# A change to a kernel

A Trainium2 kernel in raw Bass. Each change is traced through the code before it is run; then its result is given, and at the end why.

## The inputs

From the reference program:

~~~python
kernel_name = 'mk_seq_preln_d2_jaxref_r4_cd4da0'
~~~

The reference program's inputs, by name, type and shape:

~~~text
L0_attn_x: float32 [8, 1024, 256]
L0_attn_w_qkv: float32 [768, 256]
L0_attn_w_o: float32 [256, 256]
L0_attn_ln1_g: float32 [256]
L0_attn_ln1_b: float32 [256]
L0_attn_ln2_g: float32 [256]
L0_attn_ln2_b: float32 [256]
L0_attn_mlp_w1: float32 [1024, 256]
L0_attn_mlp_b1: float32 [1024]
L0_attn_mlp_w2: float32 [256, 1024]
L0_attn_mlp_b2: float32 [256]
L0_ffn_W_r: float32 [256, 256]
L0_ffn_W_k: float32 [256, 256]
L0_ffn_W_v: float32 [256, 256]
L0_ffn_mu_r: float32 [256]
L0_ffn_mu_k: float32 [256]
L1_attn_in_proj_w: float32 [1024, 256]
L1_attn_conv_w: float32 [512, 1, 4]
L1_attn_x_proj_w: float32 [96, 512]
L1_attn_dt_proj_w: float32 [512, 64]
L1_attn_dt_proj_b: float32 [512]
L1_attn_A_log: float32 [512, 16]
L1_attn_D: float32 [512]
L1_attn_out_proj_w: float32 [256, 512]
L1_ffn_Wr: float32 [256, 8]
L1_ffn_br: float32 [8]
L1_ffn_W1: float32 [8, 256, 1024]
L1_ffn_b1: float32 [8, 1024]
L1_ffn_W2: float32 [8, 1024, 256]
L1_ffn_b2: float32 [8, 256]
~~~

## The kernel

This version passes the check below. Parts that the changes do not touch are left out, as marked.

~~~python
from contextlib import ExitStack
import concourse.bass as bass
from concourse import mybir
ALU = mybir.AluOpType
ACT = mybir.ActivationFunctionType
AX = mybir.AxisListType
F32 = mybir.dt.float32
BF16 = mybir.dt.bfloat16
U32 = mybir.dt.uint32
P = 128
CREDIT = 4
class Sem:
    def __init__(self, nc, ctx, name, per=1, step=1):
        self.sem = ctx.enter_context(nc.semaphore(name))
        self.per, self.step = per, step
    def at(self, i, k=1):
        return self.sem, (CREDIT + i * self.per + k) * self.step
# ... lines 18 to 31 stand in the diff
}
ATT0 = 7
AFTER = ATT0 + 32 + LAG + 1
def uses_of(stage, step):
# ... lines 36 to 63 left out
    if stage == "middle":
# ... lines 65 to 68 left out
        if step < 12:
            return [(f"c{step - 8}", (0, 1, 6, 7)[step - 8])]
        if step == 12:
            return [("low", 2)]
        if step < 17:
# ... lines 74 to 85 stand in the diff
    if stage == "route":
        return [("pick", 4)]
    if stage == "expert":
        g, m = divmod(step, 10)
        return [(f"e{g}.{m}", 4 + m % 2)]
    return []
def weave(long, short, long_cost, short_cost):
    flat = [[(s, i, k) for s, i in run for k in range(len(STEPS[s]))] for run in (long, short)]
    order, spent, at = [], [0.0, 0.0], 0
# ... lines 95 to 116 left out
def build_block_stack(nc, d):
    BATCH, SEQ, D = d["x"].shape
    KD = D // P
    GT = 4
    G = GT * P
    GROUPS = SEQ // G
    HEADS, HD = 16, 16
    WINDOW = 128
    FF = d["mlp_w1T"].shape[1]
    KF = FF // P
    ED = d["out_wT"].shape[0]
    KE = ED // P
    NS = d["A_log"].shape[1]
    RANK = d["dt_wT"].shape[0]
    TAPS = d["conv_w"].shape[1]
    EXPERTS, _, MFF = d["W1"].shape
    KM = MFF // P
    EPS = 1e-5
# ... lines 135 to 144 stand in the diff
    for stage, i, step in order:
        for name, bank in uses_of(stage, step):
            uses[stage, i, name] = Use(bank, counted[bank], signalled[bank])
            counted[bank] += 1
            signalled[bank] += not (stage == "scan" and name[0] == "y")
    with ExitStack() as ctx:
        def sb(name, shape, dt=F32):
            return ctx.enter_context(nc.sbuf_tensor(name, shape, dt))
        banks = [ctx.enter_context(nc.psum_tensor(f"bank{i}", [P, 512], F32)) for i in range(8)]
        filled = [ctx.enter_context(nc.semaphore(f"filled{i}")) for i in range(8)]
        drained = [ctx.enter_context(nc.semaphore(f"drained{i}")) for i in range(8)]
        def free(u):
            return drained[u.bank], CREDIT + u.n
        def full(u):
            return filled[u.bank], CREDIT + u.f + 1
        def gone(u):
            return drained[u.bank], CREDIT + u.n + 1
# ... lines 162 to 170 left out
        w_dt = sb("w_dt", [RANK, ED])
        w_out = sb("w_out", [P, KE, D])
        w_route = sb("w_route", [P, KD, EXPERTS])
        b_route = sb("b_route", [1, EXPERTS])
# ... lines 175 to 181 stand in the diff
        band_first = sb("band_first", [P, 2, P])
        ones_row = sb("ones_row", [1, P])
        power = sb("power", [P, GT])
        col = {}
# ... lines 186 to 192 left out
        y = sb("y", [P, GT, D])
        z = sb("z", [P, GT, D])
        ao = z[:, :, :].rearrange("p t c -> p (t c)").rearrange("p (r a k t) -> p r a k t", r=2, a=2, k=KD)
        x1 = sb("x1", [P, GROUPS, GT, D])
# ... lines 197 to 203 stand in the diff
        rden_wide = sb("rden_wide", [P, D])
        aT = sb("aT", [P, KD, G])
# ... lines 206 to 212 left out
        diff = region_f[:, 4 * G:6 * G].rearrange("p (k t) -> p k t", k=KD)
        xp_tail = sb("xp_tail", [P, KE, TAPS - 1])
        zs = sb("zs", [P, KE, G])
        xc = sb("xc", [P, KE, G])
# ... lines 217 to 229 stand in the diff
        mean = sb("mean", [P, KD])
        scores = sb("scores", [1, 8])
        top = sb("top", [1, 8])
# ... lines 233 to 243 stand in the diff
        def sem(name, per=1, step=1):
            s = Sem(nc, ctx, name, per, step)
# ... lines 246 to 253 stand in the diff
        class Norm:
            def __init__(self, name, per):
                self.stats = sb(f"stats_{name}", [P, GT, 6])
                self.mean_var = sb(f"mean_var_{name}", [P, GT, 2])
# ... lines 258 to 276 left out
        tail_ready = sem("tail_ready")
        sp_in = sem("sp_in", 4)
# ... lines 279 to 292 stand in the diff
        pick_ready = sem("pick_ready")
        x_view = d["x"].rearrange("b (g t p) c -> (b g) p t c", g=GROUPS, p=P)
        out_view = d["out"].rearrange("b (g t p) c -> (b g) p t c", g=GROUPS, p=P)
        def flat(ap):
            return ap.rearrange("p t c -> p (t c)")
# ... lines 298 to 304 stand in the diff
                return probT[:, slot, :]
            if slot < 4:
                return x1[:, g, 2 * (slot - 2):2 * (slot - 2) + 2, :].rearrange("p t c -> p (t c)")
            return nT[:, slot - 4, 1:1 + G]
        def pe_transposes(e, src, u0, u1):
            for c, use in enumerate((u0, u1)):
                e.wait_ge(*free(use))
                for t in range(GT):
                    ins = e.transpose(banks[use.bank][:, t * P:(t + 1) * P], src[:, t, c * P:(c + 1) * P], ident[:, :])
                ins.then_inc(filled[use.bank], 1)
        def pe_product_T(e, use, lhsT, rhs, parts, rows=P):
            e.wait_ge(*free(use))
            for n in range(parts):
                ins = e.matmul(banks[use.bank][0:rows, :], lhsT(n), rhs(n), start=(n == 0), stop=(n == parts - 1))
            ins.then_inc(filled[use.bank], 1)
        def pe_product_rows(e, use, n, srcT, weight, parts, bias=None):
            e.wait_ge(*free(use))
# ... lines 322 to 332 left out
        def pe_front(e, i):
            g = i % GROUPS
            def use(name):
                return uses["front", i, name]
            def scores_of(n):
# ... lines 338 to 340 left out
                rows = slice(32 * q, 32 * q + 32)
# ... lines 342 to 349 left out
                ins.then_inc(filled[at.bank], 1)
            def turn(n):
                at = use(f"p{n}")
                e.wait_ge(*free(at))
# ... lines 354 to 358 left out
                ins.then_inc(filled[at.bank], 1)
            def values_of(last):
# ... lines 361 to 363 left out
                if k == 0:
                    e.wait_ge(*free(at))
                e.wait_ge(*gone(use(f"p{last}")))
                for m, (par, half) in enumerate(((0, 0), (0, 1), (1, 0), (1, 1))):
# ... lines 368 to 374 stand in the diff
                if p == PAIRS - 1:
                    e.wait_ge(*rden_wide_ready.at(i, c + 1))
# ... lines 377 to 379 left out
                    ins.then_inc(filled[at.bank], 1)
# ... lines 381 to 446 left out
        def pe_middle(e, i):
            def use(name):
                return uses["middle", i, name]
# ... lines 450 to 467 left out
            e.wait_ge(*gone(use("low")))
            for m in range(KE):
                pe_product_T(e, use(f"dt{m}"), lambda n: w_dt[:, m * P:(m + 1) * P], lambda n: dbc[0:RANK, :], 1)
                yield
# ... lines 472 to 507 stand in the diff
            yield
            yield
# ... lines 510 to 512 left out
        def pe_route(e, b):
            at = uses["route", b, "pick"]
            e.wait_ge(*mean_ready.at(b))
            e.wait_ge(*free(at))
            for k in range(KD):
                e.matmul(banks[at.bank][0:1, 0:EXPERTS], mean[:, k:k + 1], w_route[:, k, :], start=(k == 0), stop=False)
            e.matmul(banks[at.bank][0:1, 0:EXPERTS], ones_row[:, 0:1], b_route[:, :],
                     start=False, stop=True).then_inc(filled[at.bank], 1)
# ... lines 521 to 536 left out
        def act_transposed(e, pair, out, func=ACT.Copy, scale=None, bias=None):
# ... lines 538 to 546 left out
        def act_front(e, i):
            g = i % GROUPS
            def use(name):
                return uses["front", i, name]
# ... lines 551 to 611 left out
            for m in range(KD):
                at = use(f"rk{m}")
                e.wait_ge(*full(at))
                e.activation(aT[:, m, :], banks[at.bank][:, :], ACT.Relu).then_inc(drained[at.bank], 1)
            yield
            for n in range(GT // 2):
                at = use(f"rr{n}")
                e.wait_ge(*full(at))
                e.activation(tiles(z, n), banks[at.bank][:, :], ACT.Tanh, scale=0.5).then_inc(drained[at.bank], 1)
# ... lines 621 to 626 left out
        def act_middle(e, i):
            def use(name):
# ... lines 629 to 635 stand in the diff
                e.activation(zs[:, m, :], banks[at.bank][:, :], ACT.Silu).then_inc(drained[at.bank], 1)
                yield
            for m in range(KE):
                at = use(f"c{m}")
                e.wait_ge(*full(at))
                e.activation(xc[:, m, :], banks[at.bank][:, :], ACT.Silu).then_inc(drained[at.bank], 1)
# ... lines 642 to 649 stand in the diff
            e.wait_ge(*sp_in.at(i, 4))
            e.activation(delta[:, :, :], delta[:, :, :], ACT.Exp).then_inc(sp_exp.sem, 1)
            e.wait_ge(*sp_exp.at(i))
            for m in range(KE):
                e.activation(delta[:, m, :], delta[:, m, :], ACT.Ln, bias=1.0).then_inc(sp_ln.sem, 1)
            yield
# ... lines 656 to 683 stand in the diff
            g = i % GROUPS
            yield from range(4)
            if i > 1:
                e.wait_ge(*mean_sum.at(i // 2 - 1))
            for c in range(KD):
                at = uses["back", i, f"t5.{c}"]
                e.wait_ge(*full(at))
                e.activation(y4T[:, c, g * G:(g + 1) * G], banks[at.bank][:, :], ACT.Copy,
                             accum_out=sums[:, g, c:c + 1]).then_inc(drained[at.bank], 1)
# ... lines 693 to 695 left out
        def act_expert(e, b):
            e.wait_ge(*w_picked.at(b, 4))
            for g in range(GROUPS):
                for m in range(KM):
                    at = uses["expert", b, f"e{g}.{m}"]
                    e.wait_ge(*full(at))
                    e.activation(hT[:, m, :], banks[at.bank][:, :], ACT.Relu,
                                 bias=e_b1[:, m:m + 1]).then_inc(drained[at.bank], 1)
# ... lines 704 to 720 left out
        def dve_head(e, i):
# ... lines 722 to 731 left out
            if i:
                e.wait_ge(*full(uses["front", i - 1, "t4.1"]))
            if i > 1:
                e.wait_ge(*full(uses["back", i - 2, "t5.1"]))
            dve_apply(e, ln_h, i, 1, y, z)
            yield
        def dve_front(e, i):
            g = i % GROUPS
            def use(name):
                return uses["front", i, name]
# ... lines 742 to 745 left out
            for m in range(KD):
                at = use(f"k{m}")
                e.wait_ge(*full(at))
                e.tensor_copy(kT[:, m, WINDOW:WINDOW + G], banks[at.bank][:, :]).then_inc(drained[at.bank], 1)
                yield
            for n in range(GT // 2):
                at = use(f"v{n}")
# ... lines 753 to 759 stand in the diff
            for n in range(32 + LAG + 1):
                if n and n % PAIRS == 0 and n <= 32:
                    c = n // PAIRS - 1
# ... lines 763 to 766 left out
                if n < 32:
                    c, p = divmod(n, PAIRS)
                    at = use(f"s{n}")
                    e.wait_ge(*full(at))
                    if n >= RING:
                        e.wait_ge(*full(use(f"p{n - RING}")))
# ... lines 773 to 824 left out
            for n in range(GT // 2):
                at = use(f"rv{n}")
                e.wait_ge(*full(at))
                e.wait_ge(*gone(use(f"rr{n}")))
                e.scalar_tensor_tensor(out=tiles(z, n), in0=tiles(z, n), scalar=1.0, in1=banks[at.bank][:, :],
                                       op0=ALU.add, op1=ALU.mult).then_inc(drained[at.bank], 1)
            for n in range(GT // 2):
                xs = tiles(x1[:, g, :, :], n)
                e.wait_ge(*gone(use(f"rv{n}")))
                e.scalar_tensor_tensor(out=xs, in0=tiles(z, n), scalar=0.5, in1=xs,
                                       op0=ALU.mult, op1=ALU.add).then_inc(x2_ready.sem, 1)
# ... lines 836 to 842 left out
        def dve_middle(e, i):
            g = i % GROUPS
# ... lines 845 to 851 stand in the diff
                e.wait_ge(*tail_ready.at(i // 2))
                ins = e.tensor_copy(xpT[:, :, 0:TAPS - 1], xp_tail[:, :, :])
            ins.then_inc(xp_ready.sem, 1)
            for m in range(KE):
                at = use(f"x{m}")
                e.wait_ge(*full(at))
                e.tensor_copy(xpT[:, m, TAPS - 1:TAPS - 1 + G], banks[at.bank][:, :]).then_inc(drained[at.bank], 1)
                yield
            yield from range(9)
            for m in range(KE):
                at = use(f"dt{m}")
                e.wait_ge(*full(at))
                if i:
                    e.wait_ge(*full(uses["back", i - 1, "w1"]))
                e.tensor_scalar(delta[:, m, :], banks[at.bank][:, :], col["dt_b"][:, m:m + 1], 40.0,
                                ALU.add, ALU.min).then_inc(sp_in.sem, 1)
                yield
            yield
            for m in range(KE):
                at = use(f"dt{m}")
                e.wait_ge(*sp_ln.at(i, m + 1))
                e.scalar_tensor_tensor(out=delta[:, m, :], in0=banks[at.bank][:, :], scalar=col["dt_b"][:, m:m + 1],
                                       in1=delta[:, m, :], op0=ALU.add, op1=ALU.max).then_inc(drained[at.bank], 1)
            for m in range(KE):
                e.wait_ge(*gone(use(f"dt{m}")))
# ... lines 877 to 945 stand in the diff
            if i > 1:
                e.wait_ge(*out_stored.at(i // 2 - 1, 2))
            for n in range(GT // 2):
                at = uses["back", i, f"w{n}"]
                e.wait_ge(*full(at))
                e.tensor_tensor(tiles(x3[:, g, :, :], n), banks[at.bank][:, :], tiles(x1[:, g, :, :], n),
                                ALU.add).then_inc(drained[at.bank], 1)
# ... lines 953 to 957 left out
            e.wait_ge(*full(uses["front", min(i + 1, 2 * BATCH - 1), "t4.1"]))
# ... lines 959 to 978 left out
        def dve_expert(e, b):
            for g in range(GROUPS):
                yield from range(KM)
                for n in range(GT // 2):
# ... lines 983 to 985 left out
                    e.tensor_tensor(xs, banks[at.bank][:, :], xs, ALU.add).then_inc(drained[at.bank], 1)
                    yield
        def pool_rstd(e, ln, i, k):
            e.wait_ge(*ln.stat.at(i, 2 * k + 2))
            e.wait_ge(*ln.out.at(i, k))
            e.tensor_scalar(ln.rstd[:, :], ln.mean_var[:, :, 1], EPS, None, ALU.add).then_inc(ln.power.sem, 1)
# ... lines 992 to 1000 left out
        def pool_front(e, i):
            g = i % GROUPS
            def use(name):
                return uses["front", i, name]
# ... lines 1005 to 1014 stand in the diff
                if n > LAG and (n - LAG - 1) % PAIRS == PAIRS - 1:
                    c = (n - LAG - 1) // PAIRS
                    e.wait_ge(*gone(use(f"a{c}")))
                    e.tensor_tensor(aT[:, :, c * P:(c + 1) * P], ao[:, c % 2, 0, :, :], ao[:, c % 2, 1, :, :],
                                    ALU.mult).then_inc(aT_ready.sem, 1)
                if n and n % PAIRS == 0 and n <= 32:
                    c = n // PAIRS - 1
                    e.wait_ge(*rden_ready.at(i, c + 1))
                    if c:
                        e.wait_ge(*full(use(f"a{c - 1}")))
# ... lines 1025 to 1031 left out
            e.tensor_tensor(x1[:, g, :, :], x_in[:, :, :], y[:, :, :], ALU.add).then_inc(base_sum.sem, 1)
# ... lines 1033 to 1042 left out
            e.tensor_tensor(diff, nT[:, :, 1:1 + G], nT[:, :, 0:G], ALU.subtract).then_inc(diff_ready.sem, 1)
            yield
            for m in range(KD):
                e.wait_ge(*gone(use(f"rk{m}")))
                e.tensor_tensor(aT[:, m, :], aT[:, m, :], aT[:, m, :], ALU.mult).then_inc(k_sq.sem, 1)
# ... lines 1048 to 1054 left out
        def pool_middle(e, i):
            yield from range(11)
            if i % 2 == 0:
                for m in range(KE):
                    e.wait_ge(*gone(uses["middle", i, f"x{m}"]))
# ... lines 1060 to 1087 stand in the diff
            yield
            yield
            pool_rstd(e, ln_b, i, 0)
# ... lines 1091 to 1099 left out
        def sp_front(e, i):
            yield from range(AFTER + 2)
            if i + 1 < 2 * BATCH:
# ... lines 1103 to 1130 stand in the diff
        def sp_route(e, b):
            e.wait_ge(*pick_ready.at(b))
            pick = e.value_load(top_i[0:1, 0:1], min_val=0, max_val=EXPERTS - 1)
            e.wait_ge(*full(uses["front", min(2 * b + 2, 2 * BATCH - 1), "t4.1"]))
# ... lines 1135 to 1140 left out
            e.dma_start(e_b1[:, :], d["b1"][bass.ds(pick, 1)].rearrange("e p k -> (e p) k")).then_inc(w_picked.sem, 16)
            e.dma_start(e_b2[:, :], d["b2"][bass.ds(pick, 1)]).then_inc(w_picked.sem, 16)
# ... lines 1143 to 1157 left out
        WEIGHTS = (
# ... lines 1159 to 1165 left out
            (w_dt[:, :], d["dt_wT"]),
            (w_out[:, :, :], d["out_wT"].rearrange("(k p) n -> p k n", p=P)),
# ... lines 1168 to 1174 stand in the diff
        def run(e, head, front, middle, scan, back, route, expert):
            stages = {"head": head, "front": front, "middle": middle, "scan": scan, "back": back,
# ... lines 1177 to 1182 left out
            for (stage, i), rest in begun.items():
                assert next(rest, "end") == "end", (stage, i)
        def constants(e):
# ... lines 1186 to 1193 stand in the diff
            for s in sems:
                e.sem_inc(s.sem, CREDIT * s.step)
            for n in range(8):
                e.sem_inc(filled[n], CREDIT)
                e.sem_inc(drained[n], CREDIT)
# ... lines 1199 to 1204 stand in the diff
        @block.gpsimd
# ... lines 1206 to 1212 stand in the diff
            e.wait_ge(s_chain, 3)
            e.affine_select(out=ident[:, :], in_=ident[:, :], compare_op=ALU.not_equal, fill=1.0, base=0,
# ... lines 1215 to 1226 left out
        def _(e):
            e.memset(col["own"], 0.0).then_inc(s_dve, 1)
# ... lines 1229 to 1238 left out
            e.wait_ge(s_w, 16 * len(WEIGHTS))
            e.wait_ge(s_pool, 1)
# ... lines 1241 to 1255 stand in the diff
        def _(e):
            constants(e)
# ... lines 1258 to 1295 left out
~~~

## The check

Each version is built for the chip and then run in the instruction-level simulator with its race detector on. The run must end, and the outputs must be finite and agree with the reference within bounds. A version can fail by a data race, a semaphore race, a deadlock, NaN or inf, wrong values, a read of memory that it has not written, or a refusal by the build. The simulator fills memory that was never written with NaN and refuses most reads of bytes that still belong to an earlier tile.

## Change 1, to the kernel above

~~~diff
--- before.py
+++ after.py
@@ -18,14 +18,17 @@
 class Use:
     def __init__(self, bank, n, f):
         self.bank, self.n, self.f = bank, n, f
-ATT, LAG, RING, SUM_AT = 2.2, 2, 4, 3
+ATT, LAG, RING = 2.2, 2, 4
 QUAD = 4
+AHEAD, SUM_AT, GATE_AT = 4, 3, 4
+TILES = 64
+VECTOR_TILE = 3
 STEPS = {
     "head": [3] * 4,
     "front": [4] + [1] * 4 + [1.5] * 2 + [ATT] * (32 + LAG + 1)
     + [3, 3, 3, 4, 4, 4, 3.5, 3.5, 3, 4, 10, 2, 2, 3, 3, 3, 3],
     "middle": [1.7] * 8 + [3.4] * 4 + [4] + [1] * 4 + [4, 4],
-    "scan": [1.5] * (64 + 1 + SUM_AT),
+    "scan": [1.5] * (TILES + GATE_AT),
     "back": [3.5, 3.5, 3, 3, 3],
     "route": [10],
     "expert": ([1.7] * 8 + [7] * 2) * 2,
@@ -74,12 +77,13 @@
             return [(f"dt{step - 13}", (3, 0, 1, 6)[step - 13])]
         return []
     if stage == "scan":
-        out = [("b0", 4), ("b1", 5)] if step == 0 else []
-        if step % 2 == 0 and 0 < step < 64 and step // 2 + 1 < 32:
-            out.append((f"b{step // 2 + 1}", 4 + (step // 2 + 1) % 2))
-        if step >= 4 and step % 4 == SUM_AT and (step - SUM_AT) // 2 % 16 == 2:
-            half = (step - SUM_AT) // 32
-            out += [(f"y{half}.0", 6), (f"y{half}.1", 7)]
+        out = [("c", 7), ("b", 7)] if step == 0 else []
+        if step == 0:
+            out += [("d0", 4), ("d1", 5)]
+        elif step + 1 < TILES:
+            out.append((f"d{step + 1}", 4 + (step + 1) % 2))
+        if step >= 3 + SUM_AT and (step - 3 - SUM_AT) % 16 == 0 and step < TILES:
+            out.append((f"y{(step - 3 - SUM_AT) // 16}", 6))
         return out
     if stage == "back":
         return {0: [("w0", 4)], 1: [("w1", 5)], 4: [("t5.0", 4), ("t5.1", 5)]}.get(step, [])
@@ -135,10 +139,8 @@
     MASKED = -1e30
     QSCALE = float(HD) ** -0.5
     PAIRS = HEADS // 2
-    H = G // 2
-    CB = 4
-    STEPS_S = 4 * NS
-    assert WINDOW == P and SEQ % G == 0 and HD == 16 and GROUPS == 2 and STEPS_S == 64
+    EL = P // NS
+    assert WINDOW == P and SEQ % G == 0 and HD == 16 and GROUPS == 2 and ED // EL == TILES and KE * 16 == TILES
     order = schedule(BATCH)
     counted, signalled = [0] * 8, [0] * 8
     uses = {}
@@ -175,7 +177,10 @@
         vecs = sb("vecs", [P, 64])
         conv_w = sb("conv_w", [P, KE, TAPS])
         conv_diag = sb("conv_diag", [P, KE, TAPS, P])
-        a_neg = sb("a_neg", [P, KE, NS])
+        a_rep = sb("a_rep", [P, TILES])
+        pick_b = sb("pick_b", [RANK + 2 * NS, 2, NS, EL])
+        own_row = sb("own_row", [P, EL])
+        sum_n = sb("sum_n", [P, 4, 32])
         b2_rows = sb("b2_rows", [P, D])
         ident = sb("ident", [P, P])
         band = sb("band", [P, 2, P])
@@ -197,7 +202,7 @@
         nT = sb("nT", [P, KD, 1 + G])
         last_n = sb("last_n", [P, KD, 1])
         kT = sb("kT", [P, KD, WINDOW + G])
-        v_pad = sb("v_pad", [P, 1 + GT, PAIRS, 2, 2, HD])
+        v_pad = sb("v_pad", [P, 1 + GT, PAIRS, 3, HD])
         neg_max = sb("neg_max", [P, 2, HEADS])
         den = sb("den", [P, 2, HEADS])
         rden = sb("rden", [P, HEADS])
@@ -217,13 +222,13 @@
         dbc = sb("dbc", [RANK + 2 * NS, G])
         delta = sb("delta", [P, KE, G])
         u = sb("u", [P, KE, G])
-        state = sb("state", [P, NS, KE])
-        region_s = sb("region_s", [P, 4 * KE * H])
-        bx = region_s[:, 0:2 * KE * H].rearrange("p (r e t) -> p r e t", r=2, e=KE)
-        hc = region_s[:, 2 * KE * H:4 * KE * H].rearrange("p (r e t) -> p r e t", r=2, e=KE)
+        state = sb("state", [P, TILES])
+        region_s = sb("region_s", [P, 8 * G])
         xpT = region_s[:, 0:KE * (TAPS - 1 + G)].rearrange("p (e t) -> p e t", e=KE)
-        c_rows = sb("c_rows", [P, 2, CB, H])
-        decay = sb("decay", [P, RING, 2, H])
+        d_rows = sb("d_rows", [P, 6, G])
+        D_RING, U_RING = 6, 12
+        b_rows = sb("b_rows", [P, G])
+        c_rows = sb("c_rows", [P, G])
         x3 = sb("x3", [P, GROUPS, GT, D])
         y4T = sb("y4T", [P, KD, SEQ])
         sums = sb("sums", [P, GROUPS, KD])
@@ -233,11 +238,13 @@
         top_i = sb("top_i", [1, 8], U32)
         e_b1 = sb("e_b1", [P, KM])
         e_b2 = sb("e_b2", [1, D])
-        c_dram = nc.dram_tensor("c_rows_dram", (NS, G), F32, kind="Internal").ap()
+        delta_dram = nc.dram_tensor("delta_dram", (2, ED, G), F32, kind="Internal").ap()
+        u_dram = nc.dram_tensor("u_dram", (2, ED, G), F32, kind="Internal").ap()
         s_w = ctx.enter_context(nc.semaphore("weights_landed"))
         s_pool = ctx.enter_context(nc.semaphore("gpsimd_constants"))
         s_diag = ctx.enter_context(nc.semaphore("conv_diag_built"))
-        s_act = ctx.enter_context(nc.semaphore("a_neg_built"))
+        s_a = ctx.enter_context(nc.semaphore("a_log_landed"))
+        s_act = ctx.enter_context(nc.semaphore("a_rep_built"))
         s_chain = ctx.enter_context(nc.semaphore("constants_step"))
         s_dve = ctx.enter_context(nc.semaphore("vector_constants"))
         sems = []
@@ -246,8 +253,10 @@
             sems.append(s)
             return s
         x_landed = sem("x_landed", 1, 16)
-        c_stored = sem("c_stored", 1, 16)
-        c_landed = [sem(f"c_landed{n}", 4, 16) for n in range(2)]
+        d_stored = [sem(f"delta_stored{m}", 1, 16) for m in range(KE)]
+        u_stored = [sem(f"u_stored{m}", 1, 16) for m in range(KE)]
+        d_landed = [sem(f"delta_landed{n}", 0, 16) for n in range(D_RING)]
+        u_landed = [sem(f"u_landed{n}", 0, 16) for n in range(U_RING)]
         w_picked = sem("w_picked", 4, 16)
         w_back = sem("w_back", 2, 16)
         out_stored = sem("out_stored", 2, 16)
@@ -279,14 +288,13 @@
         sp_exp = sem("sp_exp")
         sp_ln = sem("sp_ln", 4)
         u_ready = sem("u_ready", 4)
-        bx_ready = sem("bx_ready", 32)
-        h_used = sem("h_used", 64)
-        decay_ready = sem("decay_ready", 64)
-        h_ready = sem("h_ready", 64)
-        hc_ready = sem("hc_ready", 32)
-        hc_used = sem("hc_used", 32)
-        state_ready = sem("state_ready", 48)
-        yg_ready = sem("yg_ready", 2)
+        bc_ready = sem("bc_ready")
+        bx_ready = sem("bx_ready", TILES - TILES // 4)
+        bx_own = sem("bx_own", TILES // 4)
+        hc_ready = sem("hc_ready", TILES)
+        summed = sem("summed", TILES // 4)
+        state_ready = sem("state_ready", TILES)
+        yg_ready = sem("yg_ready", KE)
         mean_sum = sem("mean_sum")
         mean_ready = sem("mean_ready")
         max_ready = sem("max_ready")
@@ -298,7 +306,27 @@
         def tiles(t, n):
             return flat(t[:, 2 * n:2 * n + 2, :])
         def states_kept(i, k):
-            return state_ready.sem, CREDIT + (i // 2) * 96 + (64 if i % 2 else 0) + (min(k, 32) if i % 2 else k)
+            return state_ready.sem, CREDIT + (i // 2) * TILES + (TILES if i % 2 else k)
+        def landed(sems_of_slots, i, k):
+            n = i * TILES + k
+            s = sems_of_slots[n % len(sems_of_slots)]
+            return s.sem, (CREDIT + n // len(sems_of_slots) + 1) * 16
+        def rows_of(i, k):
+            slot = (i * TILES + k) % U_RING
+            return region_s[:, slot * G:(slot + 1) * G] if slot < 8 else u[:, slot - 8, :]
+        def delta_of(i, k):
+            return d_rows[:, (i * TILES + k) % D_RING, :]
+        def place(k):
+            m, j = divmod(k, 16)
+            r, q = divmod(j, 4)
+            return m, q, r
+        def block_of(k):
+            m, q, r = place(k)
+            return 16 * m + 4 * q + r
+        def bx_done(i, k):
+            if k % 4 == VECTOR_TILE:
+                return bx_own.at(i, k // 4 + 1)
+            return bx_ready.at(i, k - k // 4 + 1)
         def turned(g, n):
             slot = n % TURNED
             if slot < 2:
@@ -368,7 +396,7 @@
                     for q in range(QUAD):
                         n = last - QUAD + 1 + q
                         ins = e.matmul(banks[at.bank][32 * q:32 * q + 32, k * P:(k + 1) * P],
-                                       v_pad[:, c + half, QUAD * k + q, par, :, :].rearrange("p b d -> p (b d)"),
+                                       v_pad[:, c + half, QUAD * k + q, par:par + 2, :].rearrange("p b d -> p (b d)"),
                                        turned(g, n)[:, (2 * par + half) * P:(2 * par + half + 1) * P],
                                        start=(m == 0), stop=(m == 3), skip_group_check=True)
                 ins.then_inc(values_done.sem, 1)
@@ -472,36 +500,34 @@
             yield
             yield
         def pe_scan(e, i):
-            def rows_b(r):
-                half, n = divmod(r, NS)
-                at = uses["scan", i, f"b{r}"]
-                pick = ident[0:RANK + 2 * NS, RANK + n:RANK + n + 1].broadcast_to([RANK + 2 * NS, P])
+            def use(name):
+                return uses["scan", i, name]
+            def rows_bc(name, j):
+                at = use(name)
                 e.wait_ge(*free(at))
-                e.matmul(banks[at.bank][:, 0:H], pick, dbc[:, half * H:(half + 1) * H],
+                e.matmul(banks[at.bank][:, :], pick_b[:, j, :, :].rearrange("k n e -> k (n e)"), dbc[:, :],
                          start=True, stop=True).then_inc(filled[at.bank], 1)
-            def sum_pair(half, n):
-                pairs = half * 8 + n // 2 + 1
-                e.wait_ge(*hc_ready.at(i, 2 * pairs))
-                for part in range(2):
-                    at = uses["scan", i, f"y{half}.{part}"]
-                    if n == 1:
-                        e.wait_ge(*free(at))
-                    e.matmul(banks[at.bank][:, :], ident[:, :], flat(hc[:, n // 2 % 2, 2 * part:2 * part + 2, :]),
-                             start=(n == 1), stop=(n == NS - 1)).then_inc(hc_used.sem, 1)
+            def sums(b):
+                m, _, r = place(4 * b)
+                at = use(f"y{m}")
+                if r == 0:
+                    e.wait_ge(*free(at))
+                e.wait_ge(*hc_ready.at(i, 4 * b + 4))
+                for q in range(4):
+                    ins = e.matmul(banks[at.bank][32 * q:32 * q + 32, :], sum_n[:, r, :], rows_of(i, 4 * b + q),
+                                   start=(r == 0), stop=(r == 3), skip_group_check=True)
+                ins.then_inc(summed.sem, 1)
             e.wait_ge(*gone(uses["middle", i, "low"]))
-            rows_b(0)
-            rows_b(1)
+            rows_bc("c", 1)
+            rows_bc("b", 0)
             for k in range(len(STEPS["scan"])):
-                if k < 64 and k % 2 == 0 and k and k // 2 + 1 < 2 * NS:
-                    rows_b(k // 2 + 1)
-                if k >= 4 and k % 4 == SUM_AT:
-                    pair = (k - SUM_AT) // 4 - 1
-                    sum_pair(pair // 8, 2 * (pair % 8) + 1)
+                if k >= 3 + SUM_AT and (k - 3 - SUM_AT) % 4 == 0 and k - SUM_AT < TILES:
+                    sums((k - 3 - SUM_AT) // 4)
                 yield
         def pe_back(e, i):
             def use(name):
                 return uses["back", i, name]
-            e.wait_ge(*yg_ready.at(i, 2))
+            e.wait_ge(*yg_ready.at(i, KE))
             for n in range(GT // 2):
                 pe_product_rows(e, use(f"w{n}"), n, lambda k, t: delta[:, k, t], lambda k: w_out[:, k, :], KE)
                 yield
@@ -629,7 +655,7 @@
                 return uses["middle", i, name]
             yield from range(4)
             if i:
-                e.wait_ge(*yg_ready.at(i - 1, 2))
+                e.wait_ge(*yg_ready.at(i - 1, KE))
             for m in range(KE):
                 at = use(f"z{m}")
                 e.wait_ge(*full(at))
@@ -642,8 +668,6 @@
                 yield
             at = use("low")
             e.wait_ge(*full(at))
-            if i:
-                e.wait_ge(*c_stored.at(i - 1))
             e.activation(dbc[:, :], banks[at.bank][0:RANK + 2 * NS, :], ACT.Copy).then_inc(drained[at.bank], 1)
             yield
             yield from range(3)
@@ -656,28 +680,38 @@
             yield
             yield
         def act_scan(e, i):
+            def use(name):
+                return uses["scan", i, name]
             def decays(k):
-                half, n, part = k // 32, k // 2 % NS, k % 2
-                e.wait_ge(*u_ready.at(i, 4))
-                if k > 3:
-                    e.wait_ge(*h_ready.at(i, k - 3))
-                for j in range(2):
-                    m = 2 * part + j
-                    ins = e.activation(decay[:, k % RING, j, :], delta[:, m, half * H:(half + 1) * H], ACT.Exp,
-                                       scale=a_neg[:, m, n:n + 1])
-                ins.then_inc(decay_ready.sem, 1)
+                at = use(f"d{k}")
+                e.wait_ge(*landed(d_landed, i, k))
+                e.wait_ge(*free(at))
+                j = block_of(k)
+                e.activation(banks[at.bank][:, :], delta_of(i, k), ACT.Exp,
+                             scale=a_rep[:, j:j + 1]).then_inc(filled[at.bank], 1)
             def keep_state(k):
-                half, n, part = k // 32, k // 2 % NS, k % 2
-                if i % 2 == 0 or half == 0:
-                    e.wait_ge(*h_ready.at(i, k + 1))
-                    e.activation(state[:, n, 2 * part:2 * part + 2], bx[:, k // 2 % 2, 2 * part:2 * part + 2, H - 1],
-                                 ACT.Copy).then_inc(state_ready.sem, 1)
+                if i % 2 == 0:
+                    e.wait_ge(*gone(use(f"d{k}")))
+                    e.activation(state[:, k:k + 1], rows_of(i, k)[:, G - 1:G], ACT.Copy).then_inc(state_ready.sem, 1)
+            if i == 0:
+                e.wait_ge(s_a, 16 * NS)
+                e.activation(a_rep[:, :], a_rep[:, :], ACT.Exp).then_inc(s_act, 1)
+                e.wait_ge(s_act, 1)
+                e.activation(a_rep[:, :], a_rep[:, :], ACT.Copy, scale=-1.0).then_inc(s_act, 1)
+                e.wait_ge(s_act, 2)
+            for name, rows in (("c", c_rows), ("b", b_rows)):
+                at = use(name)
+                e.wait_ge(*full(at))
+                if i:
+                    e.wait_ge(*hc_ready.at(i - 1, TILES))
+                ins = e.activation(rows[:, :], banks[at.bank][:, :], ACT.Copy)
+                ins.then_inc(drained[at.bank] if name == "c" else bc_ready.sem, 1)
             decays(0)
             decays(1)
             for k in range(len(STEPS["scan"])):
-                if k + 2 < 64:
-                    decays(k + 2)
-                if 0 < k <= 64:
+                if k and k + 1 < TILES:
+                    decays(k + 1)
+                if 0 < k <= TILES:
                     keep_state(k - 1)
                 yield
         def act_back(e, i):
@@ -753,7 +787,7 @@
                 e.wait_ge(*full(at))
                 for par in range(2):
                     ins = e.tensor_copy(
-                        v_pad[:, 1 + 2 * n:3 + 2 * n, :, par, par, :],
+                        v_pad[:, 1 + 2 * n:3 + 2 * n, :, 2 * par, :],
                         banks[at.bank][:, :].rearrange("p (t a b d) -> p t a b d", t=2, b=2, d=HD)[:, :, :, par, :])
                 ins.then_inc(drained[at.bank], 1)
                 yield
@@ -845,7 +879,7 @@
             def use(name):
                 return uses["middle", i, name]
             if i:
-                e.wait_ge(*hc_used.at(i - 1, 32))
+                e.wait_ge(*summed.at(i - 1, TILES // 4))
             if g == 0:
                 ins = e.memset(xpT[:, :, 0:TAPS - 1], 0.0)
             else:
@@ -877,69 +911,41 @@
                 e.tensor_tensor(u[:, m, :], delta[:, m, :], xc[:, m, :], ALU.mult).then_inc(u_ready.sem, 1)
             yield
         def dve_scan(e, i):
-            def place(k):
-                return k // 32, k // 2 % NS, k % 2
+            def use(name):
+                return uses["scan", i, name]
             def times_b(k):
-                half, n, part = place(k)
-                es, ts = slice(2 * part, 2 * part + 2), slice(half * H, (half + 1) * H)
-                at = uses["scan", i, f"b{k // 2}"]
-                e.wait_ge(*full(at))
-                e.wait_ge(*u_ready.at(i, 4))
-                if k == 0 and i % 2 == 0:
-                    e.wait_ge(*tail_ready.at(i // 2))
-                if k > 3:
-                    e.wait_ge(*h_used.at(i, k - 3))
-                    e.wait_ge(*states_kept(i, k - 3))
-                if n % 2 and k >= 6:
-                    e.wait_ge(*hc_ready.at(i, 2 * ((k // 2 - 1) // 2)))
-                ins = e.tensor_tensor(
-                    bx[:, k // 2 % 2, es, :], u[:, es, ts],
-                    banks[at.bank][:, 0:H].rearrange("p (o t) -> p o t", o=1).broadcast_to([P, 2, H]), ALU.mult)
-                if part:
-                    ins.then_inc(drained[at.bank], 1)
-                else:
-                    ins.then_inc(bx_ready.sem, 1)
+                at, rows = use("b"), rows_of(i, k)
+                e.wait_ge(*full(at))
+                e.wait_ge(*landed(u_landed, i, k))
+                ins = e.tensor_tensor(rows, rows, banks[at.bank][:, :], ALU.mult)
+                ins.then_inc(bx_own.sem, 1)
+                if k + 4 >= TILES:
+                    e.wait_ge(*bx_own.at(i, TILES // 4))
+                    e.wait_ge(*bc_ready.at(i))
+                    e.sem_inc(drained[at.bank], 1)
             def run_h(k):
-                half, n, part = place(k)
-                first = i % 2 == 0 and half == 0
-                e.wait_ge(*decay_ready.at(i, k + 1))
-                if part == 0:
-                    e.wait_ge(*bx_ready.at(i, k // 2 + 1))
-                else:
-                    e.wait_ge(*gone(uses["scan", i, f"b{k // 2}"]))
-                if not first:
-                    if half:
-                        e.wait_ge(*states_kept(i, k - 31))
-                    else:
-                        e.wait_ge(*states_kept(i - 1, k + 33))
-                for j in range(2):
-                    m = 2 * part + j
-                    ins = e.tensor_tensor_scan(
-                        bx[:, k // 2 % 2, m, :], decay[:, k % RING, j, :], bx[:, k // 2 % 2, m, :],
-                        0.0 if first else state[:, n, m:m + 1], ALU.mult, ALU.add)
-                ins.then_inc(h_ready.sem, 1)
-            def gate(half):
-                ts = slice(half * H, (half + 1) * H)
-                e.wait_ge(*hc_used.at(i, 16 * half + 16))
-                for m in range(KE):
-                    at, j = uses["scan", i, f"y{half}.{m // 2}"], m % 2
-                    ins = e.scalar_tensor_tensor(
-                        out=xc[:, m, ts], in0=xc[:, m, ts], scalar=col["D"][:, m:m + 1],
-                        in1=banks[at.bank][:, j * H:(j + 1) * H], op0=ALU.mult, op1=ALU.add)
-                    if j:
-                        ins.then_inc(drained[at.bank], 1)
-                e.wait_ge(*gone(uses["scan", i, f"y{half}.0"]))
-                e.wait_ge(*gone(uses["scan", i, f"y{half}.1"]))
-                e.wait_ge(*decay_ready.at(i, 64 if half else 36))
-                e.tensor_tensor(delta[:, :, ts], xc[:, :, ts], zs[:, :, ts], ALU.mult).then_inc(yg_ready.sem, 1)
-            times_b(0)
+                at, rows = use(f"d{k}"), rows_of(i, k)
+                e.wait_ge(*full(at))
+                e.wait_ge(*bx_done(i, k))
+                if i % 2:
+                    e.wait_ge(*states_kept(i - 1, k + 1))
+                e.tensor_tensor_scan(rows, banks[at.bank][:, :], rows, state[:, k:k + 1] if i % 2 else 0.0,
+                                     ALU.mult, ALU.add).then_inc(drained[at.bank], 1)
+            def gate(m):
+                at = use(f"y{m}")
+                e.wait_ge(*summed.at(i, 4 * m + 4))
+                e.scalar_tensor_tensor(out=xc[:, m, :], in0=xc[:, m, :], scalar=col["D"][:, m:m + 1],
+                                       in1=banks[at.bank][:, :], op0=ALU.mult, op1=ALU.add).then_inc(drained[at.bank], 1)
+                e.wait_ge(*gone(at))
+                e.wait_ge(*d_stored[m].at(i))
+                e.tensor_tensor(delta[:, m, :], xc[:, m, :], zs[:, m, :], ALU.mult).then_inc(yg_ready.sem, 1)
             for k in range(len(STEPS["scan"])):
-                if k < 64:
-                    if k + 1 < 64:
-                        times_b(k + 1)
+                if k + 1 < TILES and (k + 1) % 4 == VECTOR_TILE:
+                    times_b(k + 1)
+                if k < TILES:
                     run_h(k)
-                if k > 4 and k % 32 == SUM_AT:
-                    gate(k // 32 - 1)
+                if k >= 15 + GATE_AT and (k - 15 - GATE_AT) % 16 == 0:
+                    gate((k - 15 - GATE_AT) // 16)
                 yield
         def dve_back(e, i):
             g = i % GROUPS
@@ -1005,10 +1011,10 @@
             e.wait_ge(*full(use("t1.0")))
             if g == 0:
                 e.memset(kT[:, :, 0:WINDOW], 0.0)
-                ins = e.memset(v_pad[:, 0, :, :, :, :], 0.0)
+                ins = e.memset(v_pad[:, 0, :, :, :], 0.0)
             else:
                 e.tensor_copy(kT[:, :, 0:WINDOW], kT[:, :, G:G + WINDOW])
-                ins = e.tensor_copy(v_pad[:, 0, :, :, :, :], v_pad[:, GT, :, :, :, :])
+                ins = e.tensor_copy(v_pad[:, 0, :, :, :], v_pad[:, GT, :, :, :])
             ins.then_inc(carry_in.sem, 1)
             yield from range(7)
             for n in range(32 + LAG + 1):
@@ -1060,28 +1066,24 @@
                 e.tensor_copy(xp_tail[:, :, :], xpT[:, :, G:G + TAPS - 1]).then_inc(tail_ready.sem, 1)
             yield from range(8)
         def pool_scan(e, i):
+            def times_b(k):
+                if k % 4 != VECTOR_TILE:
+                    rows = rows_of(i, k)
+                    e.wait_ge(*landed(u_landed, i, k))
+                    e.tensor_tensor(rows, rows, b_rows[:, :], ALU.mult).then_inc(bx_ready.sem, 1)
             def times_c(k):
-                n, part, r = k // 2 % NS, k % 2, k // 2
-                es = slice(2 * part, 2 * part + 2)
-                pair = k // 4
-                e.wait_ge(*h_ready.at(i, k + 1))
-                e.wait_ge(*c_landed[r // CB % 2].at(i, r // CB // 2 + 1))
-                if n % 2:
+                rows = rows_of(i, k)
+                e.wait_ge(*gone(uses["scan", i, f"d{k}"]))
+                if i % 2 == 0:
                     e.wait_ge(*states_kept(i, k + 1))
-                elif pair > 1:
-                    e.wait_ge(*hc_used.at(i, 2 * (pair - 1)))
-                e.tensor_tensor(
-                    bx[:, 1, es, :] if n % 2 else hc[:, n // 2 % 2, es, :], bx[:, r % 2, es, :],
-                    c_rows[:, r // CB % 2, r % CB:r % CB + 1, :].broadcast_to([P, 2, H]),
-                    ALU.mult).then_inc(h_used.sem, 1)
-                if n % 2 and part:
-                    e.wait_ge(*h_used.at(i, k + 1))
-                    for q in range(2):
-                        es = slice(2 * q, 2 * q + 2)
-                        e.tensor_tensor(hc[:, n // 2 % 2, es, :], hc[:, n // 2 % 2, es, :], bx[:, 1, es, :],
-                                        ALU.add).then_inc(hc_ready.sem, 1)
+                e.tensor_tensor(rows, rows, c_rows[:, :], ALU.mult).then_inc(hc_ready.sem, 1)
+            e.wait_ge(*bc_ready.at(i))
+            times_b(0)
+            times_b(1)
             for k in range(len(STEPS["scan"])):
-                if 0 < k <= 64:
+                if k + 2 < TILES:
+                    times_b(k + 2)
+                if 0 < k <= TILES:
                     times_c(k - 1)
                 yield
         def pool_back(e, i):
@@ -1103,28 +1105,40 @@
                 e.wait_ge(*base_sum.at(i))
                 e.dma_start(x_in[:, :, :], x_view[i + 1]).then_inc(x_landed.sem, 16)
             yield from range(15)
-        def load_c(e, i, block):
-            half, n0 = divmod(block, NS // CB)
-            if block > 1:
-                e.wait_ge(*h_used.at(i, 8 * (block - 1)))
-            elif i:
-                e.wait_ge(*h_used.at(i - 1, 64))
-            e.dma_start(c_rows[:, block % 2, :, :], c_dram[n0 * CB:(n0 + 1) * CB, half * H:(half + 1) * H].rearrange(
-                "(o n) t -> o n t", o=1).broadcast_to([P, CB, H])).then_inc(c_landed[block % 2].sem, 16)
         def sp_middle(e, i):
-            yield from range(12)
-            e.wait_ge(*gone(uses["middle", i, "low"]))
-            if i:
-                e.wait_ge(*c_landed[1].at(i - 1, 4))
-                e.wait_ge(*c_landed[0].at(i - 1, 4))
-            e.dma_start(c_dram, dbc[RANK + NS:RANK + 2 * NS, :]).then_inc(c_stored.sem, 16)
-            e.wait_ge(*c_stored.at(i))
-            load_c(e, i, 0)
-            yield from range(7)
+            yield from range(18)
+            for m in range(KE):
+                e.wait_ge(*gone(uses["middle", i, f"dt{m}"]))
+                e.dma_start(delta_dram[i % 2, m * P:(m + 1) * P, :], delta[:, m, :]).then_inc(d_stored[m].sem, 16)
+            for m in range(KE):
+                e.wait_ge(*u_ready.at(i, m + 1))
+                e.dma_start(u_dram[i % 2, m * P:(m + 1) * P, :], u[:, m, :]).then_inc(u_stored[m].sem, 16)
+            yield
         def sp_scan(e, i):
+            def load(k):
+                m, rows = place(k)[0], slice(EL * block_of(k), EL * block_of(k) + EL)
+                if k % 16 == 0:
+                    e.wait_ge(*d_stored[m].at(i))
+                if k >= D_RING:
+                    e.wait_ge(*full(uses["scan", i, f"d{k - D_RING}"]))
+                e.dma_start(delta_of(i, k), delta_dram[i % 2, rows, :].rearrange(
+                    "(o e) t -> o e t", o=1).broadcast_to([NS, EL, G])).then_inc(
+                        d_landed[(i * TILES + k) % D_RING].sem, 16)
+                if k == 0:
+                    for n in range(KE):
+                        e.wait_ge(*u_stored[n].at(i))
+                    if i % 2 == 0:
+                        e.wait_ge(*tail_ready.at(i // 2))
+                if k >= U_RING:
+                    e.wait_ge(*summed.at(i, (k - U_RING) // 4 + 1))
+                e.dma_start(rows_of(i, k), u_dram[i % 2, rows, :].rearrange(
+                    "(o e) t -> o e t", o=1).broadcast_to([NS, EL, G])).then_inc(
+                        u_landed[(i * TILES + k) % U_RING].sem, 16)
+            for k in range(AHEAD):
+                load(k)
             for k in range(len(STEPS["scan"])):
-                if k % (2 * CB) == 0 and k // (2 * CB) + 1 < 2 * NS // CB:
-                    load_c(e, i, k // (2 * CB) + 1)
+                if k + AHEAD < TILES:
+                    load(k + AHEAD)
                 yield
         def sp_back(e, i):
             yield from range(5)
@@ -1168,7 +1182,6 @@
             (w_route[:, :, :], d["Wr"].rearrange("(k p) n -> p k n", p=P)),
             (b_route[:, :], d["br"]),
             (conv_w[:, :, :], d["conv_w"].rearrange("(k p) n -> p k n", p=P)),
-            (a_neg[:, :, :], d["A_log"].rearrange("(k p) n -> p k n", p=P)),
             (b2_rows[:, :], d["mlp_b2"].broadcast_to([P, D])),
         ) + MLP_WEIGHTS + tuple((col[n], d[n]) for n in (
             "ln1_g", "ln1_b", "ln2_g", "ln2_b", "mlp_b1", "mu_r", "mu_k", "dt_b", "D"))
@@ -1186,8 +1199,7 @@
             e.wait_ge(s_w, 16 * len(WEIGHTS))
             e.wait_ge(s_pool, 1)
             e.wait_ge(s_dve, 3)
-            e.wait_ge(s_diag, 1)
-            e.wait_ge(s_act, 2)
+            e.wait_ge(s_diag, 3)
         block = ctx.enter_context(nc.Block())
         @block.sync
         def _(e):
@@ -1199,6 +1211,9 @@
             for dst, src in WEIGHTS:
                 e.dma_start(dst, src).then_inc(s_w, 16)
             e.dma_start(x_in[:, :, :], x_view[0]).then_inc(x_landed.sem, 16)
+            for n in range(NS):
+                e.dma_start(a_rep[EL * n:EL * n + EL, :], d["A_log"][:, n:n + 1].rearrange("(j e) o -> e (j o)", e=EL),
+                            allow_slow_non_contiguous=True).then_inc(s_a, 16)
             constants(e)
             run(e, sp_head, sp_front, sp_middle, sp_scan, sp_back, sp_route, sp_expert)
             e.wait_ge(*out_stored.at(BATCH - 1, 2))
@@ -1206,7 +1221,7 @@
         def _(e):
             e.memset(ident[:, :], 0.0).then_inc(s_chain, 1)
             e.memset(band[:, :, :], 0.0).then_inc(s_chain, 1)
-            e.memset(v_pad[:, :, :, :, :, :], 0.0)
+            e.memset(v_pad[:, :, :, :, :], 0.0)
             e.memset(ones_row[:, :], 1.0)
             e.memset(power[:, :], -0.5)
             e.memset(kT[:, :, :], 0.0).then_inc(s_chain, 1)
@@ -1241,15 +1256,20 @@
             for m in range(KE):
                 for k in range(TAPS):
                     ins = e.tensor_scalar(conv_diag[:, m, k, :], ident[:, :], conv_w[:, m, k:k + 1], None, ALU.mult)
+            for j in range(2):
+                at = RANK + j * NS
+                e.tensor_copy(pick_b[:, j, :, :], ident[0:RANK + 2 * NS, at:at + NS].rearrange(
+                    "k (n o) -> k n o", o=1).broadcast_to([RANK + 2 * NS, NS, EL]))
+            e.memset(sum_n[:, :, :], 0.0).then_inc(s_diag, 1)
+            e.tensor_reduce(own_row[:, :], ident[:, :].rearrange("p (n e) -> p e n", e=EL), AX.X, ALU.add).then_inc(s_diag, 1)
+            e.wait_ge(s_diag, 2)
+            for r in range(4):
+                ins = e.tensor_copy(sum_n[:, r, EL * r:EL * r + EL], own_row[:, :])
             ins.then_inc(s_diag, 1)
             constants(e)
             run(e, dve_head, dve_front, dve_middle, dve_scan, dve_back, dve_route, dve_expert)
         @block.scalar
         def _(e):
-            e.wait_ge(s_w, 16 * len(WEIGHTS))
-            e.activation(a_neg[:, :, :], a_neg[:, :, :], ACT.Exp).then_inc(s_act, 1)
-            e.wait_ge(s_act, 1)
-            e.activation(a_neg[:, :, :], a_neg[:, :, :], ACT.Copy, scale=-1.0).then_inc(s_act, 1)
             constants(e)
             run(e, act_head, act_front, act_middle, act_scan, act_back, act_route, act_expert)
         @block.tensor
~~~

### Trace

1. Hunks, in order:
- Constants: `AHEAD, SUM_AT, GATE_AT = 4, 3, 4`, TILES 64, 68 scan steps.
- `uses_of("scan")`: c and b on bank 7, `d{k}` alternating on 4/5, `y{m}` on 6.
- EL = P//NS = 8.
- Buffers: `a_rep`, `pick_b`, `own_row`, `sum_n`, `d_rows`, `b_rows` and `c_rows`; `v_pad` with 3 slots; `state` [P,64]; `region_s` 8*G.
- DRAM `delta_dram` and `u_dram`; new semaphores; index helpers.
- `values_of` and the v copies take the 3-slot layout.
- pe_scan, act_scan, dve_scan, pool_scan, sp_middle and sp_scan are rewritten.
- act_middle loses its `c_stored` wait; dve_middle waits on `summed`.
- Constants: A_log loaded by 16 DMAs on `s_a`; `s_diag` reaches 3.

2. Space. `v_pad` falls from 10240 to 7680 B. `decay` plus old `c_rows` were 16384 B; `d_rows` 12288 + `b_rows` 2048 + `c_rows` 2048 is 16384. `region_s` stays at 4096 floats. `pick_b` 1024, `sum_n` 512 and `own_row` 32 add less than was saved; `a_rep` equals `a_neg`. The total shrinks.

3. `v_pad`. The data lands at slot `2 * par`; slot 1 stays zero from the first memset. `par:par+2` gives [V0,0] or [0,V1], the old zero-padded pair. The carry copy moves all three slots. The values are kept.

4. Constants. `own_row[p,e]` sums `ident` over n, so it is 1 where p%8==e. `sum_n[:, r, 8r:8r+8]` takes it after `s_diag` ≥ 2, which needs both memset and reduce. The last copy gives 3, and `constants` waits for 3; conv_diag and pick_b precede it on the same FIFO engine. `a_rep[8n+e, j] = A_log[8j+e, n]`, and Act waits for `s_a` 16*16 before Exp, with `s_act` 1 and 2 between dependent steps.

5. Mapping. Tile k has m,q,r and block 16m+4q+r, so its channels are 128m+32q+8r+e. `sums(b)` writes partitions 32q..32q+31 of bank 6, with columns 8r+e nonzero. That matches `xc[:, m, :]`. Does `start=(r == 0)` in four quadrants clear a neighbour? The Trainium skill's PSUM page makes the zero region the bank times the written quadrants, so each group of 32 partitions is its own. `pick_b` yields partition 8n+e = row RANK+j*NS+n of dbc: B for j=0, C for j=1.

6. Trip counts. `sums` runs at k=6,10,...,66 (b=15: 66-3=63<64), so 16 times. `y{m}` uses are at 6,22,38,54; gates at 19,35,51,67, with 67 the last step. `y1` at 22 follows the gate of `y0` at 19. All uses drain once: c by Act, b by `sem_inc` at tile 63, d by `run_h`, y by `gate`. `name[0] == "y"` excludes only y from `filled`, as pe_scan increments `summed` for it.

7. Bank 7. PE b waits for Act's c drain, then Act copies b and raises `bc_ready`. Could Vector's `times_b(3)` read bank 7 while Act reads it? `times_b` itself waits only on `full` and the load. But Vector's k=0 trip runs `run_h(0)` first, waiting `bx_ready` 1; Pool's `times_b(0)` comes after `e.wait_ge(*bc_ready.at(i))`. The chain orders Act's read before tile 3, so no collision there.

8. `bx_done`: tiles 0,1,2 need 1,2,3; tile 4 needs 4; tile 62 needs 62-15+1=48, the full per-block count. Tile 63 needs `bx_own` 16. The final `sem_inc` waits for `bx_own` 16 and `bc_ready`, so both readers have finished.

9. Rings. `load(k)` reuses a d slot after `full(d{k-6})`, meaning Act finished reading it. A u slot waits `summed` (k-12)//4+1, the group holding tile k-12. At step k=8, load(12) needs `summed` 1, from PE step 6. load(63) at step 59 needs 13, from PE step 54. Each slot has its own semaphore, so no two in-flight DMAs share one. Block 1 starts at u slot 4 and d slot 4; 64 mod 12 = 4. Its first loads lack ring waits, but `d_stored[0].at(1)` follows Vector's `full(back 0, w1)`, hence all gates and sums of block 0.

10. Aliases. xpT spans 2060 floats, slots 0..4. The load waits `u_stored`, which follows u, dt, low and the convolution; even blocks also wait `tail_ready`. Slots 8..11 are u itself, and all four `u_stored` are awaited at k=0. dve_middle waits `summed.at(i - 1, 16)` before rewriting xpT and u. The gate waits `d_stored[m]` before overwriting delta.

11. Removed `c_stored` wait: dbc's readers are now PE only. Act itself waited `full(b)` in the previous scan, and the dt products drained earlier, so dbc may be overwritten.

12. State. Even blocks keep the final column after `gone(d{k})`; Pool overwrites the row only after `states_kept(i, k + 1)`. Odd blocks read states with `states_kept(i - 1, k + 1)`. 64 increments per pair match the formula. c_rows and b_rows are rewritten only after `hc_ready.at(i - 1, 64)`.

13. Deadlock by steps. Act `decays(k+1)` at step k needs `run_h(k-1)`, step k-1. `run_h(k)` needs Pool's step k-2, or Vector's own `times_b` at k-1. Pool's `times_b(k+2)` needs SP step k-2. `times_c(k-1)` at step k needs Act's keep in the same step, which needs only earlier work. Step 0 runs PE c, Act c, PE b, Act b, Pool, Vector: acyclic. One residue: front's bank list is partly left out, so its use of bank 7 during the long hold cannot be checked. The old scan also held 6 and 7 for long spans.

14. Operand rules. Act writes fp32 into PSUM; Vector's scan takes one PSUM and one SBUF tensor; Pool touches SBUF only. The DMAs write [128,512] from a [16,8,512] broadcast source: element counts agree, though the ranks differ. `(j o)` joins a size-1 column. The Trainium skill does not say whether a builder objects to either. sp_middle yields 18+1=19, matching its stage.

15. Weighing: no race, wrong index or missing wait was found. The riskiest new access is the reload of row slots, closed by `e.wait_ge(*summed.at(i, (k - U_RING) // 4 + 1))`. What remains is the DMA shape form and unseen bank use. The forecast is a pass.

Verdict before the run: it passes the check (chance of passing: 77 in 100).

### Result

The version passed the check. It also gave the right result on a Trainium2 chip.

## Why change 1 passed

A near version failed with a semaphore race:

~~~text
SemaphoreRace: SP (I-195) waits for semaphore $124 delta_stored >= 80, which can be met by SP (I-179) (incremented it to 80) and also by SP (I-185) (incremented it to 128): on hardware the wait may pass after either.
~~~

From that version to this one:

~~~diff
--- before.py
+++ after.py
@@ -254,6 +254,6 @@
             return s
         x_landed = sem("x_landed", 1, 16)
-        d_stored = sem("delta_stored", KE, 16)
-        u_stored = sem("u_stored", KE, 16)
+        d_stored = [sem(f"delta_stored{m}", 1, 16) for m in range(KE)]
+        u_stored = [sem(f"u_stored{m}", 1, 16) for m in range(KE)]
         d_landed = [sem(f"delta_landed{n}", 0, 16) for n in range(D_RING)]
         u_landed = [sem(f"u_landed{n}", 0, 16) for n in range(U_RING)]
@@ -938,5 +938,5 @@
                                        in1=banks[at.bank][:, :], op0=ALU.mult, op1=ALU.add).then_inc(drained[at.bank], 1)
                 e.wait_ge(*gone(at))
-                e.wait_ge(*d_stored.at(i, m + 1))
+                e.wait_ge(*d_stored[m].at(i))
                 e.tensor_tensor(delta[:, m, :], xc[:, m, :], zs[:, m, :], ALU.mult).then_inc(yg_ready.sem, 1)
             for k in range(len(STEPS["scan"])):
@@ -1110,8 +1110,8 @@
             for m in range(KE):
                 e.wait_ge(*gone(uses["middle", i, f"dt{m}"]))
-                e.dma_start(delta_dram[i % 2, m * P:(m + 1) * P, :], delta[:, m, :]).then_inc(d_stored.sem, 16)
+                e.dma_start(delta_dram[i % 2, m * P:(m + 1) * P, :], delta[:, m, :]).then_inc(d_stored[m].sem, 16)
             for m in range(KE):
                 e.wait_ge(*u_ready.at(i, m + 1))
-                e.dma_start(u_dram[i % 2, m * P:(m + 1) * P, :], u[:, m, :]).then_inc(u_stored.sem, 16)
+                e.dma_start(u_dram[i % 2, m * P:(m + 1) * P, :], u[:, m, :]).then_inc(u_stored[m].sem, 16)
             yield
         def sp_scan(e, i):
@@ -1119,5 +1119,5 @@
                 m, rows = place(k)[0], slice(EL * block_of(k), EL * block_of(k) + EL)
                 if k % 16 == 0:
-                    e.wait_ge(*d_stored.at(i, m + 1))
+                    e.wait_ge(*d_stored[m].at(i))
                 if k >= D_RING:
                     e.wait_ge(*full(uses["scan", i, f"d{k - D_RING}"]))
@@ -1126,5 +1126,6 @@
                         d_landed[(i * TILES + k) % D_RING].sem, 16)
                 if k == 0:
-                    e.wait_ge(*u_stored.at(i, KE))
+                    for n in range(KE):
+                        e.wait_ge(*u_stored[n].at(i))
                     if i % 2 == 0:
                         e.wait_ge(*tail_ready.at(i // 2))
~~~

The easiest place to break was the hand-off of `delta` and `u` through DRAM. SP issues four `delta` stores without waiting for one another's completion, then four `u` stores. The scan reads them back tile by tile.

The line that keeps this right is `d_stored = [sem(f"delta_stored{m}", 1, 16) for m in range(KE)]`. `u_stored` is split the same way, but the message names only `delta_stored`, and the near version's wait `u_stored.at(i, KE)` already needed all four `u` stores. `d_stored[m].at(i)` is (4 + i + 1)·16, 80 in block 0. Only the store of slice m can raise that semaphore there. The next store on it follows `full(back, w1)`, which follows the gate that waited for the first.

The near version had one `delta_stored` with `KE` increments per block. Its start is 64, so the four stores take it to 80, 96, 112 and 128. The message names SP I-195 waiting for 80, met by I-179 (to 80) or I-185 (to 128). I-195 is the wait before `load(0)` in block 0, the only wait of SP on that semaphore for 80. A later store's increments could satisfy it before slice 0 has landed.

The rule is in the message. The skill's DMA page supports it: engines finish independently, so a partial count on a semaphore shared by DMAs in flight does not tell which bytes landed. It advises one semaphore per slot in flight.

The trace in hindsight. The forecast was right.

The deciding point was only touched. Step 9 says of the load rings "Each slot has its own semaphore", and step 10 cites `d_stored[m]` and `u_stored`. Neither asks whether the four `delta` stores may share a semaphore, which is where the near version broke. Step 15 instead ranks the row-slot reload as riskiest.

Step 10's "2060 floats" assumes `TAPS` = 4. Step 13 leaves front's use of bank 7 to left-out lines.

The pass settles step 14's doubt on the broadcast DMA ranks and the `(j o)` view for this build, and step 13's doubt on bank 7 for the simulator. The chip run gave the right result.

To carry over. When a change issues several DMAs without waiting between them and then waits for each alone, check that every increment a wait does not count is ordered after that wait or after the increments it counts.
